# A change to a kernel

A Trainium2 kernel in raw Bass. Each change is traced through the code before it is run; then its result is given, and at the end why.

## The inputs

The reference program's inputs, by name, type and shape:

~~~text
x: float32 [8, 64, 256]
ctx_768: float32 [8, 1601, 192]
L0_xattn_Wq: float32 [256, 1024]
L0_xattn_Wk: float32 [192, 1024]
L0_xattn_Wv: float32 [192, 1024]
L0_xattn_Wo: float32 [1024, 256]
L0_xattn_bo: float32 [256]
L0_attn_norm_w: float32 [256]
L0_attn_x_proj_w: float32 [144, 256]
L0_attn_dt_proj_w: float32 [256, 16]
L0_attn_dt_proj_b: float32 [256]
L0_attn_A_log: float32 [256, 64]
L0_attn_D: float32 [256]
L0_attn_out_proj_w: float32 [256, 256]
L0_ffn_weight: float32 [256, 256]
L0_ffn_bias: float32 [256]
~~~

## The kernel

This version passes the check below. Parts that the changes do not touch are left out, as marked.

~~~python
from contextlib import ExitStack
import concourse.bass as bass
from concourse import mybir
F32 = mybir.dt.float32
F32R = mybir.dt.float32r
ALU = mybir.AluOpType
ACT = mybir.ActivationFunctionType
AX = mybir.AxisListType
P = 128
LN_EPS = 1e-5
RMS_EPS = 1e-6
FP6_MAX = 7.5
FP6_BLOCK = 32
SCALE_FLOOR = 1e-30
ROUND = 1.5 * 2.0 ** 23
FIRST, LOOP_FROM, LOOP_TO, LAST = -1, 3, 7, 10
def perceiver_layer(nc, x, ctx, Wq, Wk, Wv, Wo, bo, norm_w, x_proj_w, dt_proj_w, dt_proj_b,
                    A_log, D, out_proj_w, ffn_w, ffn_b, out):
    NB, NQ, DM = x.shape
    NK, DC = ctx.shape[1], ctx.shape[2]
    INNER = Wq.shape[1]
    DH = 64
    TILES = INNER // P
    NT = NB * TILES
    DT = DC - P
    KT = -(-NK // P)
    KLAST = NK - (KT - 1) * P
    NKP = NK + NK % 2
    NG = -(-KT // 4)
    GROUPS = [(-(-KT * g // NG), -(-KT * (g + 1) // NG) - -(-KT * g // NG)) for g in range(NG)]
    CHUNKS = [(k * P, min(n * P, NK - k * P)) for k, n in GROUPS]
    RH, RW = DC + 2, 2 * DC + 2
    STATE = A_log.shape[1]
    RANK = dt_proj_w.shape[1]
    NS = 16
    SLICES = 2 * STATE // NS
    SG = STATE // NS
    RT = NB * NQ // P
    assert NG == len(CHUNKS) == SG == 4 and TILES == SLICES == NB == 8 and NQ == DH and DM == 2 * P
    es = ExitStack()
    with es:
        def sb(name, shape, dt=F32):
            return es.enter_context(nc.sbuf_tensor(name, shape, dt))
        def sem(name):
            return es.enter_context(nc.semaphore(name))
# ... lines 46 to 58 left out
        bias_r = sb("bias_r", [P, DM])
# ... lines 60 to 78 left out
        st = sb("st", [P, RT, 6])
        mv = sb("mv", [P, RT, 2])
        ve = sb("ve", [P, RT])
        rs0 = sb("rs0", [P, RT])
        rs1 = sb("rs1", [P, RT])
        xln = sb("xln", [P, 2, DM])
# ... lines 85 to 91 left out
        ypart = [sb(f"ypart{i}", [P, 2, SG + 1, NQ]) for i in range(2)]
        yT = sb("yT", [P, 2, NQ])
        fq = [sb(f"fq{i}", [P, DM]) for i in range(2)]
        fqT = sb("fqT", [P, 2, NQ])
        fscale = sb("fscale", [P, 2, DM // FP6_BLOCK])
# ... lines 97 to 99 left out
        bank = [es.enter_context(nc.psum_tensor(f"bank{i}", [P, 512], F32)) for i in range(8)]
# ... lines 101 to 104 left out
        bc_scratch = nc.dram_tensor("bc_scratch", [NB, P, NQ], F32, kind="Internal").ap()
        q_scratch = nc.dram_tensor("q_scratch", [NB, P, TILES, NQ], F32, kind="Internal").ap()
        def flat(t):
            return t[:] if len(t.shape) == 2 else t[:].rearrange("p a b -> p (a b)")
# ... lines 109 to 124 left out
        s_odve, s_oact = sem("open_dve"), sem("open_act")
# ... lines 126 to 136 left out
        s_t1, s_t2, s_t4, s_t5, s_t6 = (sem(n) for n in ("out_projected", "norms_transposed", "bc_projected",
                                                        "dt_projected", "y_projected"))
# ... lines 139 to 144 left out
        s_fch, s_fvar, s_fln, s_frsq = (sem(n) for n in ("ffn_dve_chain", "ffn_variance", "ffn_log", "ffn_rsqrt_guess"))
        s_fq, s_fT, s_fmm = sem("ffn_quantized"), sem("ffn_transposed"), sem("ffn_projected")
# ... lines 147 to 151 left out
        def tile_live(b, j, lag):
            return not isinstance(b, int) or 0 <= TILES * b + j - lag < NT
        def batch_live(b, lag):
            return not isinstance(b, int) or 0 <= b - lag < NB
        def misc_uses(b, j):
            return ([("q", tile_live(b, j, -1)), ("oT", tile_live(b, j, 3)), ("ctx", batch_live(b, -1)),
                     ("tail", batch_live(b, 1) and j in (2, 4, 5, 6)),
                     ("y", batch_live(b, 3) and j == 1), ("fw", isinstance(b, int) and b == 0 and j == 7),
                     ("fT", batch_live(b, 3) and j == 7), ("fmm", batch_live(b, 3) and j == 7)])
        def misc_in(b):
            return sum(bool(live) for j in range(TILES) for _, live in misc_uses(b, j))
        def misc_before(b, j, kind):
            n = 0
            if isinstance(b, int):
                n = sum(misc_in(i) for i in range(FIRST, b))
            else:
                n = (b - LOOP_FROM) * misc_in(LOOP_FROM) + sum(misc_in(i) for i in range(FIRST, LOOP_FROM))
            n += sum(bool(live) for i in range(j) for _, live in misc_uses(b, i))
            for k, live in misc_uses(b, j):
                if k == kind:
                    return n
                n += bool(live)
        def pipeline(eng, body):
            for b in range(FIRST, LOOP_FROM):
                body(b, b % 2)
            with eng.Fori(0, (LOOP_TO - LOOP_FROM) // 2) as i:
                body(2 * i + LOOP_FROM, LOOP_FROM % 2)
                body(2 * i + LOOP_FROM + 1, 1 - LOOP_FROM % 2)
            for b in range(LOOP_TO, LAST + 1):
                body(b, b % 2)
        def late(batch, s):
            return isinstance(batch, int) and SLICES * batch + s >= SLICES * (NB - 2) + 2
        def raw_loaded(batch, g):
            if g % 2 == 0:
                return 64 * batch + 32 * (g // 2 + 1)
            return 96 * batch + (32 if g == 1 else 96)
        def key_rows(kt):
            return P if kt < KT - 1 else KLAST
        def wait(eng, s, value):
            if not isinstance(value, int) or value > 0:
                eng.wait_ge(s, value)
        def settle(eng):
            eng.sem_inc(s_settled, 1)
        def half(par):
            return slice(NQ * par, NQ * par + NQ)
        def residual(b, par):
            v = x_rows[half(par)].rearrange("p r (c d) -> p (r c) d", c=2)
            if isinstance(b, int):
                return x_rows[half(par), b // 2, :]
            return v[:, bass.ds(b - par, 2), :].rearrange("p c d -> p (c d)")
        O_LN0 = 1 + 4 + 1
        TAIL_STEPS = 7
        FFN_STEPS = 24
        OPEN_ACT, OPEN_DVE = 0, 1
        OPEN_BY = [k % 2 for k in range(8 + 2 + 8 + 3)]
        OPEN_BANKS = [[bank[0], bank[1]], [bank[2], bank[3]]]
        O_WK, O_X, O_Q, O_XP, O_DTW, O_OP = 0, 8, 10, 18, 19, 20
        def open_place(k):
            who = OPEN_BY[k]
            n = sum(w == who for w in OPEN_BY[:k])
            return who, n, OPEN_BANKS[who][n % 2]
        block = es.enter_context(nc.Block())
        @block.sync
        def _(sp):
            sp.dma_start(x_rows[:], x.rearrange("(r a) q d -> (a q) r d", a=2)).then_inc(s_x, 16)
            sp.dma_start(wk_a, Wk[0:P, :]).then_inc(s_wk, 16)
            sp.dma_start(wk_b, Wk[P:DC, :]).then_inc(s_wk, 16)
            def load_raw(batch, g):
# ... lines 220 to 251 left out
            def opening(j):
                for m in {2: (0, 1), 3: (2, 3), 4: (4, 5), 5: (6, 7)}.get(j, ()):
                    who, n, _ = open_place(O_Q + m)
                    sp.wait_ge(s_oev[who], n + 1)
                    sp.dma_start(q_scratch[:, :, m, :].rearrange("b p q -> p b q"),
                                 q_stage[m % 2].rearrange("p (b q) -> p b q", b=NB)).then_inc(s_qst[m % 2], 16)
                if j == 7:
                    for i in range(2):
                        sp.wait_ge(s_qst[i], 16 * TILES // 2)
                    sp.wait_ge(s_cleared, 1)
                    sp.sem_inc(s_opened, 1)
            def load_bc(batch, g):
                if isinstance(batch, int):
                    src = bc_scratch[batch]
                else:
                    src = bc_scratch[bass.ds(batch, 1)].rearrange("o s q -> (o s) q")
                src = src.rearrange("(w g n) q -> w g (n q)", w=2, g=SG)[:, g, :]
                sp.dma_start(bcr[g % 2][:], src.partition_broadcast(P)).then_inc(s_bcr[g % 2], 16)
            def load_queries(b, par):
                nxt = 1 - par
                wait(sp, s_qp, TILES * b)
                settle(sp)
                for h in range(2):
                    if isinstance(b, int):
                        src = q_scratch[b + 1, half(h)]
                    else:
                        src = q_scratch[bass.ds(b + 1, 1), half(h)].rearrange("o p t q -> (o p) t q")
                    sp.dma_start(qd[nxt][half(h), :, half(h)], src).then_inc(s_qd[nxt], 16)
            def body(b, par):
                first = isinstance(b, int) and b == FIRST
                if isinstance(b, int) and b == 0:
                    sp.wait_ge(s_opened, 5)
                if batch_live(b, -1) and not first:
                    load_queries(b, par)
                for j in range(TILES):
                    if first:
                        opening(j)
                        if j == 7:
                            load_queries(b, par)
                    if batch_live(b, 2) and j == 0:
                        wait(sp, s_hc, SLICES * (b - 2))
                        settle(sp)
                        load_bc(b - 2, 1)
                    if batch_live(b, 2) and j in (2, 4):
                        sp.wait_ge(s_hc, SLICES * (b - 2) + j)
                        settle(sp)
                        load_bc(b - 2, j // 2 + 1)
                    if j % 2 == 1:
                        g = j // 2
                        nb, ng = (b + 1, g + 2) if g < 2 else (b + 2, g - 2)
                        if batch_live(b, -1):
                            sp.wait_ge(s_ct, 8 * (b + 1) + j + 1)
                            settle(sp)
                            sp.wait_ge(s_rowH, NG * (b + 1) + g + 1)
                            settle(sp)
                            sp.wait_ge(s_rowL, NG * (b + 1) + g + 1)
                            settle(sp)
                            if not isinstance(nb, int):
                                load_raw(nb % NB, ng)
                            elif nb < NB:
                                load_raw(nb, ng)
                    if batch_live(b, 1) and j == 6:
                        sp.wait_ge(s_misc, misc_before(b, 5, "tail") + 1)
                        settle(sp)
                        if isinstance(b, int):
                            dst = bc_scratch[b - 1]
                        else:
                            dst = bc_scratch[bass.ds(b - 1, 1)].rearrange("o s q -> (o s) q")
                        sp.dma_start(dst, bc[:]).then_inc(s_bcst, 16)
                    if batch_live(b, 1) and j == 7:
                        sp.wait_ge(s_bcst, 16 * b)
                        settle(sp)
                        wait(sp, s_hc, SLICES * (b - 1) - 2)
                        settle(sp)
                        load_bc(b - 1, 0)
                    if batch_live(b, 3) and j == 7:
                        sp.wait_ge(s_misc, misc_before(b, j, "fmm") + 1)
                        settle(sp)
                        if isinstance(b, int):
                            dst = out[b - 3]
                        else:
                            dst = out[bass.ds(b - 3, 1)].rearrange("o q d -> (o q) d")
                        sp.dma_start(dst, residual(b - 3, 1 - par)).then_inc(s_out, 16)
            pipeline(sp, body)
            sp.wait_ge(s_out, 16 * NB)
        @block.gpsimd
        def _(pool):
            pool.memset(ident[:], 0.0).then_inc(s_id0, 1)
            pool.wait_ge(s_id0, 1)
            pool.affine_select(out=ident[:], in_=ident[:], compare_op=ALU.not_equal, fill=1.0, base=0,
                               pattern=[[-1, P]], channel_multiplier=1).then_inc(s_ident, 1)
            pool.memset(one_c[:], 1.0)
            for i in range(2):
                pool.memset(qd[i][:], 0.0)
                pool.memset(rows[i][:, :, DC:DC + 1].bitcast(F32), 1.0)
                pool.memset(rows[i][:, :, DC + 1:RH].bitcast(F32), 0.0)
                pool.memset(ctH[i][:, NK:NKP].bitcast(F32), 0.0)
                pool.memset(ctL[i][:, NK:NKP].bitcast(F32), 0.0)
                pool.memset(ctT[i][:, NK:NKP].bitcast(F32), 0.0)
            pool.memset(zdt[:], 0.0).then_inc(s_cleared, 1)
            pool.wait_ge(s_cleared, 1)
            pool.sem_inc(s_opened, 1)
            def hc(batch, s):
                k = SLICES * batch + s
                g = s // 2
                pool.wait_ge(s_scan, k + 1)
                pool.tensor_tensor(hs[s % 2][:], hs[s % 2][:],
                                   bcr[g % 2][:, 1, :].rearrange("p (n q) -> p n q", n=NS), ALU.mult).then_inc(s_hc, 1)
            def prepare(batch, par, s):
                k = SLICES * batch + s
                g, h = s // 2, s % 2
                wait(pool, s_scan, k - 1)
                if not late(batch, s):
                    pool.tensor_tensor(dA[s % 2][:, :, 1:NQ],
                                   dt_[par][:, h, 1:NQ].unsqueeze(1).broadcast_to([P, NS, NQ - 1]),
                                   negA[:, h, NS * g:NS * g + NS].unsqueeze(2).broadcast_to([P, NS, NQ - 1]),
                                   ALU.mult).then_inc(s_dta, 1)
                wait(pool, s_red, k - 1)
                pool.wait_ge(s_bcr[g % 2], 16 * (2 * batch + g // 2 + 1))
                pool.tensor_tensor(hs[s % 2][:],
                                   dtx[par][:, h, :].unsqueeze(1).broadcast_to([P, NS, NQ]),
                                   bcr[g % 2][:, 0, :].rearrange("p (n q) -> p n q", n=NS), ALU.mult).then_inc(s_u, 1)
            def body(b, par):
                if isinstance(b, int) and b == 1:
                    pool.wait_ge(s_opened, 5)
                    pool.wait_ge(s_fwq, 1)
                    for i in range(2):
                        last = pool.memset(dA[i][:, :, 0:1], 0.0)
                    last.then_inc(s_dzero, 1)
                for j in range(TILES):
                    if batch_live(b, 3) and j == 0 and not late(b - 3, SLICES - 1):
                        hc(b - 3, SLICES - 1)
                    if batch_live(b, 2):
                        if j == 0:
                            pool.wait_ge(s_dt, b - 1)
                            prepare(b - 2, par, 0)
                        elif not late(b - 2, j - 1):
                            hc(b - 2, j - 1)
                        if j + 1 < SLICES:
                            prepare(b - 2, par, j + 1)
                    if batch_live(b, -1) and j % 2 == 1:
                        g = j // 2
                        k0, n = GROUPS[g]
                        nxt = 1 - par
                        pool.wait_ge(s_rowH, NG * (b + 1) + g + 1)
                        pool.tensor_tensor(rows[nxt][:, k0:k0 + n, RH:RW], raw[g % 2][:, 0:n, 0:DC],
                                           rows[nxt][:, k0:k0 + n, 0:DC].bitcast(F32),
                                           ALU.subtract).then_inc(s_rowL, 1)
            pipeline(pool, body)
        @block.scalar
        def _(act):
            step = [0]
            def link(ins, s=s_oact):
                step[0] += 1
                ins.then_inc(s, 1)
                act.wait_ge(s, step[0])
            def open_copy(k, dst, shape=None, scale=1.0):
                who, n, bk = open_place(k)
                act.wait_ge(s_ope[who], n + 1)
                act.activation(dst, shape(bk), ACT.Copy, scale=scale).then_inc(s_oev[who], 1)
            nc.scalar.preload_act_table_set("natural_log_exp_and_others")
            act.wait_ge(s_odve, 1)
            link(act.activation(rs0[:], ve[:], ACT.Ln))
            link(act.activation(rs1[:], rs0[:], ACT.Exp, scale=-0.5))
# ... lines 416 to 433 left out
            def high_of_group(t, g):
                k0, n = GROUPS[g]
                act.wait_ge(s_pt, NG * t + g + 1)
                wait(act, s_pv, NG * t + g - 1)
                act.activation(ptH[g % 2][:, 0:n, :], pt_bank[g % 2][:, 0:n * P].rearrange("p (n q) -> p n q", n=n),
                               ACT.Copy).then_inc(s_ptH, 1)
            def exp_of_chunk(t, c):
                c0, n = CHUNKS[c]
                act.wait_ge(s_nmax, t + 1)
                wait(act, s_pt, NG * (t - 1) + c + 1)
                act.activation(prob[:, c0:c0 + n], bank[c][:, 0:n], ACT.Exp, bias=nmax[:, 0:1]).then_inc(s_exp, 1)
            def decay(b, par, s):
                k = SLICES * (b - 2) + s
                if late(b - 2, s):
                    act.wait_ge(s_dt, b - 1)
                    act.wait_ge(s_scan, k - 1)
                    for n in range(NS):
                        last = act.activation(dA[s % 2][:, n, 1:NQ], dt_[par][:, s % 2, 1:NQ], ACT.Exp,
                                              scale=negA[:, s % 2, NS * (s // 2) + n:NS * (s // 2) + n + 1])
                    last.then_inc(s_dA, 1)
                else:
                    act.wait_ge(s_dta, k + 1)
                    act.activation(dA[s % 2][:, :, 1:NQ], dA[s % 2][:, :, 1:NQ], ACT.Exp).then_inc(s_dA, 1)
            def body(b, par):
                nxt = 1 - par
                B = b - 1
                if isinstance(b, int) and b == 0:
                    act.wait_ge(s_opened, 5)
                for j in range(TILES):
# ... lines 463 to 469 left out
                    if batch_live(b, 3) and j == 2:
                        h = half(nxt)
                        act.wait_ge(s_fvar, b - 2)
                        act.activation(rs0[h, 2:3], ve[h, 2:3], ACT.Ln).then_inc(s_fln, 1)
                        act.wait_ge(s_fln, b - 2)
                        act.activation(rs1[h, 2:3], rs0[h, 2:3], ACT.Exp, scale=-0.5).then_inc(s_frsq, 1)
                    if tile_live(b, j, 1):
                        exp_of_chunk(t - 1, 1)
# ... lines 478 to 495 left out
                    if batch_live(b, 1) and j == 3:
                        act.wait_ge(s_var, b)
                        act.activation(rs0[half(nxt), 0:2], ve[half(nxt), 0:2], ACT.Ln).then_inc(s_ach, 1)
                        act.wait_ge(s_ach, 2 * B + 1)
                        act.activation(rs1[half(nxt), 0:2], rs0[half(nxt), 0:2], ACT.Exp, scale=-0.5).then_inc(s_rsq, 1)
                    if batch_live(b, -1) and j % 2 == 1:
                        g = j // 2
                        k0, n = GROUPS[g]
                        act.wait_ge(s_raw[g % 2], raw_loaded(b + 1, g))
                        wait(act, s_pv, NG * TILES * b)
                        act.activation(rows[nxt][:, k0:k0 + n, 0:DC], raw[g % 2][:, 0:n, 0:DC], ACT.Copy).then_inc(s_rowH, 1)
                    if tile_live(b, j, 1):
                        high_of_group(t - 1, 2)
                    if tile_live(b, j, 3):
                        act.wait_ge(s_ao, t - 2)
                        tl = (j - 3) % TILES
                        act.activation(ao[par if j >= 3 else nxt][:, tl, :], ao_bank[:, 0:NQ], ACT.Copy).then_inc(s_aoc, 1)
                    if tile_live(b, j, 1):
                        high_of_group(t - 1, 3)
# ... lines 515 to 520 left out
                    if batch_live(b, 1) and j == 4:
                        act.wait_ge(s_t2, b)
                        for h in range(2):
                            act.activation(ypart[nxt][:, h, SG, :], misc[:, NQ * h:NQ * h + NQ], ACT.Copy, scale=D_c[:, h:h + 1])
# ... lines 525 to 527 left out
                    if batch_live(b, 1) and j == 5:
                        act.wait_ge(s_t4, b)
                        wait(act, s_bcst, 16 * B)
                        act.activation(bc[:], misc[:, 0:NQ], ACT.Copy)
                        act.activation(dlo[:], misc[0:RANK, NQ:2 * NQ], ACT.Copy).then_inc(s_misc, 1)
                    if batch_live(b, 1) and j == 6:
                        act.wait_ge(s_t5, b)
                        wait(act, s_dt, B)
                        for h in range(2):
                            last = act.activation(zdt[:, h, :], misc[:, NQ * h:NQ * h + NQ], ACT.Identity,
# ... lines 538 to 543 left out
                    if batch_live(b, 1) and j == 6:
                        act.wait_ge(s_misc, misc_before(b, j, "tail") + 1)
                        act.activation(sp1[:], zdt[:], ACT.Abs).then_inc(s_ach, 1)
                        act.wait_ge(s_ach, 2 * b)
                        act.activation(sp1[:], sp1[:], ACT.Exp, scale=-1.0).then_inc(s_sp, 1)
                        act.wait_ge(s_sp, 2 * B + 1)
                        act.activation(sp1[:], sp1[:], ACT.Ln, bias=one_c[:]).then_inc(s_sp, 1)
            pipeline(act, body)
        @block.vector
        def _(dve):
            step = [0]
            def link(ins):
                step[0] += 1
                ins.then_inc(s_odve, 1)
                dve.wait_ge(s_odve, step[0])
            def open_copy(k, dst, shape, scale=None):
                who, n, bk = open_place(k)
                dve.wait_ge(s_ope[who], n + 1)
                if scale is None:
                    dve.tensor_copy(dst, shape(bk)).then_inc(s_oev[who], 1)
                else:
                    dve.tensor_scalar(dst, shape(bk), scale, None, ALU.mult).then_inc(s_oev[who], 1)
            def newton(link, r1, r0, v):
                link(0, dve.tensor_tensor(r0, r1, r1, ALU.mult))
                link(1, dve.tensor_tensor(r0, r0, v, ALU.mult))
                link(2, dve.tensor_scalar(r0, r0, -0.5, 1.5, ALU.mult, ALU.add))
                link(3, dve.tensor_tensor(r0, r0, r1, ALU.mult))
            def mx_quantize(v, a, b, c, d, scale, inv):
                vb, ab, db = (m.rearrange("p (k e) -> p k e", e=FP6_BLOCK) for m in (v, a, d))
                shape = list(vb.shape)
                return [
                    lambda: dve.tensor_reduce(scale, vb, AX.X, ALU.max, apply_absolute_value=True),
                    lambda: dve.tensor_scalar(scale, scale, 1.0 / FP6_MAX, SCALE_FLOOR, ALU.mult, ALU.max),
                    lambda: dve.reciprocal(inv, scale),
                    lambda: dve.tensor_tensor(ab, vb, inv.unsqueeze(2).broadcast_to(shape), ALU.mult),
                    lambda: dve.tensor_tensor(b, a, a, ALU.mult),
                    lambda: dve.tensor_scalar(c, b, 16.0, None, ALU.is_ge),
                    lambda: dve.tensor_scalar(b, b, 4.0, None, ALU.is_ge),
                    lambda: dve.tensor_scalar(d, c, -2.0, 8.0, ALU.mult, ALU.add),
                    lambda: dve.scalar_tensor_tensor(d, b, -4.0, d, ALU.mult, ALU.add),
                    lambda: dve.tensor_tensor(a, a, d, ALU.mult),
                    lambda: dve.tensor_scalar(b, b, -0.125, -0.125, ALU.mult, ALU.add),
                    lambda: dve.scalar_tensor_tensor(b, c, 1.0, b, ALU.add, ALU.mult),
                    lambda: dve.tensor_scalar(d, a, ROUND, ROUND, ALU.add, ALU.subtract),
                    lambda: dve.tensor_tensor(a, d, a, ALU.subtract),
                    lambda: dve.scalar_tensor_tensor(d, a, 0.5, d, ALU.is_ge, ALU.subtract),
                    lambda: dve.tensor_tensor(d, d, b, ALU.mult),
                    lambda: dve.tensor_tensor(ab, db, scale.unsqueeze(2).broadcast_to(shape), ALU.mult),
                ]
            dve.wait_ge(s_x, 16)
            for r in range(RT):
                last = dve.bn_stats(st[:, r, :], x_rows[:, r, :])
            last.then_inc(s_dst, 1)
            dve.wait_ge(s_dst, 1)
            for r in range(RT):
                last = dve.bn_aggr(mv[:, r, :], st[:, r, :])
            last.then_inc(s_dst, 1)
            dve.wait_ge(s_dst, 2)
            link(dve.tensor_scalar(ve[:], mv[:, :, 1], LN_EPS, None, ALU.add))
            dve.wait_ge(s_oact, 2)
            newton(lambda n, ins: link(ins), rs1[:], rs0[:], ve[:])
            for r in range(RT):
                last = dve.tensor_scalar(x0[:, r, :], x_rows[:, r, :], mv[:, r, 0:1], rs0[:, r:r + 1],
                                         ALU.subtract, ALU.mult)
            link(last)
            def opening(j):
                if j == 1:
                    for m in range(1, TILES, 2):
                        open_copy(O_WK + m, wkT[:, m, :], lambda bk: bk[:, 0:2 * P])
                    open_copy(O_X + 1, xT0[:, 1, :], lambda bk: bk[:])
                if j in (2, 3, 4, 5):
                    m = 2 * (j - 2) + 1
                    if m >= 2:
                        dve.wait_ge(s_qst[m % 2], 16 * (m // 2))
                    open_copy(O_Q + m, q_stage[m % 2], lambda bk: bk[:], scale=DH ** -0.5)
                if j == 6:
                    open_copy(O_DTW, dtwT[:], lambda bk: bk[0:RANK, 0:DM])
                    dve.wait_ge(s_ws, 16 * 7)
                    link(dve.tensor_tensor(x_rows[:], x_rows[:], bo_r.unsqueeze(1).broadcast_to([P, RT, DM]), ALU.add))
                if j == 7:
                    dve.wait_ge(s_oact, 3)
                    link(dve.tensor_scalar(negA[:], negA[:], -1.0, None, ALU.mult))
                    dve.wait_ge(s_oev[OPEN_DVE], sum(w == OPEN_DVE for w in OPEN_BY))
                    dve.sem_inc(s_opened, 1)
            weight = fw_rows.rearrange("p h d -> p (h d)")
            w_tmp = [flat(hs[i])[:, 2 * DM * n:2 * DM * n + 2 * DM] for i in range(2) for n in range(2)]
            weight_ops = mx_quantize(weight, w_tmp[0], *w_tmp[1:], ypart[0][:, 0, 0, 0:2 * DM // FP6_BLOCK], ypart[0][:, 0, 1, 0:2 * DM // FP6_BLOCK])
            weight_ops.append(lambda: dve.tensor_copy(weight, w_tmp[0]))
            def low_of_group(t, g):
                k0, n = GROUPS[g]
                dve.wait_ge(s_ptH, NG * t + g + 1)
                dve.tensor_tensor(ptL[g % 2][:, 0:n, :], pt_bank[g % 2][:, 0:n * P].rearrange("p (n q) -> p n q", n=n),
                                  ptH[g % 2][:, 0:n, :].bitcast(F32), ALU.subtract).then_inc(s_ptL, 1)
            def chunk_max(t, c):
                _, n = CHUNKS[c]
                dve.wait_ge(s_scores, NG * t + c + 1)
                dve.tensor_reduce(cmax[:, c:c + 1], bank[c][:, 0:n], AX.X, ALU.max).then_inc(s_cmax, 1)
            def reduce_slice(batch, par, s):
                dve.wait_ge(s_hc, SLICES * batch + s + 1)
                dve.tensor_reduce(ypart[par][:, s % 2, s // 2, :], hs[s % 2][:].rearrange("p n q -> p q n"),
                                  AX.X, ALU.add).then_inc(s_red, 1)
            def ffn_link(b, n, ins):
                ins.then_inc(s_fch, 1)
                dve.wait_ge(s_fch, FFN_STEPS * (b - 3) + n + 1)
            def ffn_ops(par, b, j):
                h = half(par)
                r = residual(b - 3, par)
                v, mean = fq[0][h, :], mv[h, 1, 0:1]
                quant = mx_quantize(v, v, fq[1][h, :], xln[h, 0, :], xln[h, 1, :], fscale[h, 0, :], fscale[h, 1, :])
                if j == 1:
                    settle(dve)
                    ffn_link(b, 0, dve.bn_stats(st[h, 1, :], r))
                    settle(dve)
                    ffn_link(b, 1, dve.bn_aggr(mv[h, 1, :], st[h, 1, :]))
                    dve.tensor_scalar(ve[h, 2:3], mv[h, 1, 1:2], LN_EPS, None, ALU.add).then_inc(s_fvar, 1)
                if j == 2:
                    r0, r1 = rs0[h, 2:3], rs1[h, 2:3]
                    dve.wait_ge(s_frsq, b - 2)
                    newton(lambda n, ins: ffn_link(b, 2 + n, ins), r1, r0, ve[h, 2:3])
                    ffn_link(b, 6, dve.tensor_scalar(v, r, mean, r0, ALU.subtract, ALU.mult))
                if j == 3:
                    ffn_link(b, 7, dve.tensor_tensor(r, r, bias_r[h, :], ALU.add))
                for i in {3: (0, 1, 2), 4: (3, 4), 5: (5, 6, 7, 8, 9), 6: (10, 11, 12, 13, 14, 15)}.get(j, ()):
                    if i == 5:
                        dve.wait_ge(s_t2, min(b, NB) if isinstance(b, int) else b)
                    ffn_link(b, 8 + i, quant[i]())
                if j == 6:
                    quant[16]().then_inc(s_fq, 1)
            def body(b, par):
                nxt = 1 - par
                B = b - 1
                if isinstance(b, int) and b == 0:
                    dve.wait_ge(s_opened, 5)
                for j in range(TILES):
                    t = TILES * b + j
                    if isinstance(b, int) and b == FIRST:
                        opening(j)
                    if tile_live(b, j, -1):
                        i = (j + 1) % 2
                        dve.wait_ge(s_qpH, t + 2)
                        dve.tensor_tensor(qpL[i][:].rearrange("p a q -> p (a q)"), misc[:, 0:2 * P],
                                          qpH[i][:].rearrange("p a q -> p (a q)").bitcast(F32), ALU.subtract).then_inc(s_misc, 1)
                    if tile_live(b, j, 2):
                        dve.wait_ge(s_pv, NG * (t - 1))
                        dve.reciprocal(rinv[:], o_bank[:, DC:DC + 1]).then_inc(s_och, 1)
                        dve.wait_ge(s_och, 2 * (t - 2) + 1)
                        dve.tensor_scalar(olow[:], o_bank[:, RH:RW], rinv[:], None, ALU.mult).then_inc(s_och, 1)
                        dve.wait_ge(s_och, 2 * (t - 2) + 2)
                        wait(dve, s_oT, t - 3)
                        dve.scalar_tensor_tensor(osb[j % 2][:], o_bank[:, 0:DC], rinv[:], olow[:],
                                                 ALU.mult, ALU.add).then_inc(s_o, 1)
                    if tile_live(b, j, 0):
                        chunk_max(t, 0)
# ... lines 697 to 700 left out
                    if batch_live(b, 3) and j == 0:
                        if not late(b - 3, SLICES - 1):
                            reduce_slice(b - 3, nxt, SLICES - 1)
                        dve.wait_ge(s_red, SLICES * (b - 2))
                        dve.tensor_reduce(yT[:], ypart[nxt][:].rearrange("p h g q -> p h q g"), AX.X, ALU.add).then_inc(s_y, 1)
                    if batch_live(b, 2) and j >= 1 and not late(b - 2, j - 1):
                        reduce_slice(b - 2, par, j - 1)
                    if tile_live(b, j, 1):
                        low_of_group(t - 1, 1)
                    if batch_live(b, -1):
# ... lines 711 to 714 left out
                        if j % 2 == 0:
                            dve.tensor_tensor(ctL[nxt][:, k0 * P:k0 * P + w], misc[:, 0:w],
                                              ctH[nxt][:, k0 * P:k0 * P + w].bitcast(F32), ALU.subtract).then_inc(s_misc, 1)
                        else:
                            v = ctT[nxt][DT:P, k0 * P:k0 * P + w]
                            dve.tensor_tensor(v, misc[DT:P, 0:w], v.bitcast(F32), ALU.subtract).then_inc(s_misc, 1)
                    if tile_live(b, j, 0):
                        chunk_max(t, 2)
                    if tile_live(b, j, 1):
                        low_of_group(t - 1, 2)
                    if tile_live(b, j, 0):
                        chunk_max(t, 3)
                        dve.wait_ge(s_cmax, NG * (t + 1))
                        wait(dve, s_exp, NG * t)
                        dve.tensor_reduce(nmax[:, 0:1], cmax[:], AX.X, ALU.max, negate=True).then_inc(s_nmax, 1)
                    if tile_live(b, j, 1):
                        low_of_group(t - 1, 3)
                    if batch_live(b, 3) and j == 1:
                        dve.wait_ge(s_t6, b - 2)
                        r = residual(b - 3, nxt)
                        dve.tensor_tensor(r, misc[half(nxt), 0:DM], r, ALU.add).then_inc(s_misc, 1)
                        dve.wait_ge(s_misc, misc_before(b, j, "y") + 1)
                    if batch_live(b, 3):
                        ffn_ops(nxt, b, j)
                    if batch_live(b, 3) and j == 7:
                        dve.wait_ge(s_fmm, b - 2)
                        r = residual(b - 3, nxt)
                        dve.tensor_tensor(r, misc[half(nxt), 0:DM], r, ALU.add).then_inc(s_misc, 1)
                    if isinstance(b, int) and b == 0:
                        for ins in weight_ops[3 * j:3 * j + 3]:
# ... lines 745 to 747 left out
                    if batch_live(b, 1) and j == 2:
                        h = half(nxt)
                        r = residual(B, nxt)
                        dve.wait_ge(s_t1, b)
                        dve.tensor_tensor(r, misc[h, 0:DM], r, ALU.add).then_inc(s_misc, 1)
                        dve.wait_ge(s_misc, misc_before(b, j, "tail") + 1)
                        k = TAIL_STEPS * B
                        settle(dve)
                        dve.bn_stats(st[h, 0, :], r).then_inc(s_tch, 1)
                        dve.wait_ge(s_tch, k + 1)
                        settle(dve)
                        dve.bn_aggr(mv[h, 0, :], st[h, 0, :]).then_inc(s_tch, 1)
                        dve.wait_ge(s_tch, k + 2)
                        dve.tensor_scalar(ve[h, 0:1], mv[h, 0, 1:2], LN_EPS, None, ALU.add)
                        dve.tensor_scalar(ve[h, 1:2], mv[h, 0, 1:2], 1.0 + RMS_EPS, RMS_EPS * LN_EPS,
                                          ALU.mult, ALU.add).then_inc(s_var, 1)
                    if batch_live(b, 2):
                        s = j
# ... lines 766 to 769 left out
                        dve.tensor_tensor_scan(out=hflat, data0=dA[s % 2][:].rearrange("p n q -> p (n q)"), data1=hflat,
                                               initial=0.0, op0=ALU.mult, op1=ALU.add).then_inc(s_scan, 1)
                        if late(b - 2, s):
                            dve.wait_ge(s_scan, k + 1)
# ... lines 774 to 778 left out
                    if batch_live(b, 1) and j == 3:
# ... lines 780 to 782 left out
                        dve.wait_ge(s_rsq, b)
                        dve.tensor_tensor(rs0[h, 0:2], rs1[h, 0:2], rs1[h, 0:2], ALU.mult).then_inc(s_tch, 1)
                        dve.wait_ge(s_tch, k + 1)
                        dve.tensor_tensor(rs0[h, 0:2], rs0[h, 0:2], ve[h, 0:2], ALU.mult).then_inc(s_tch, 1)
                        dve.wait_ge(s_tch, k + 2)
                        dve.tensor_scalar(rs0[h, 0:2], rs0[h, 0:2], -0.5, 1.5, ALU.mult, ALU.add).then_inc(s_tch, 1)
                        dve.wait_ge(s_tch, k + 3)
                        dve.tensor_tensor(rs0[h, 0:2], rs0[h, 0:2], rs1[h, 0:2], ALU.mult).then_inc(s_tch, 1)
                        dve.wait_ge(s_tch, k + 4)
                        for i in range(2):
                            last = dve.tensor_scalar(xln[h, i, :], r, mv[h, 0, 0:1], rs0[h, i:i + 1], ALU.subtract, ALU.mult)
                        last.then_inc(s_norm, 1)
                    if batch_live(b, 1) and j == 7:
                        dve.wait_ge(s_sp, 2 * b)
                        dve.scalar_tensor_tensor(dt_[nxt][:], zdt[:], 0.0, sp1[:], ALU.max, ALU.add).then_inc(s_tch, 1)
                        dve.wait_ge(s_tch, TAIL_STEPS * b)
                        dve.tensor_tensor(dtx[nxt][:], dt_[nxt][:], xnT[:], ALU.mult).then_inc(s_dt, 1)
            pipeline(dve, body)
        @block.tensor
        def _(pe):
            def open_use(k):
                who, n, bk = open_place(k)
                wait(pe, s_oev[who], n - 1)
                return s_ope[who], bk
            def transpose_square(bk, src):
                for h in range(2):
                    for o in range(2):
                        last = pe.transpose(bk[:, DM * h + P * o:DM * h + P * o + P], src[:, o, P * h:P * h + P], ident[:])
                return last
            def opening(j):
# ... lines 813 to 827 left out
                if j in (2, 3, 4, 5):
# ... lines 829 to 833 left out
                    for m in (2 * (j - 2), 2 * (j - 2) + 1):
                        done, bk = open_use(O_Q + m)
                        pe.matmul(bk[:], wq_v[0][:, m * P:m * P + P], xT0[:, 0, :], start=True, stop=False)
                        pe.matmul(bk[:], wq_v[1][:, m * P:m * P + P], xT0[:, 1, :], start=False, stop=True).then_inc(done, 1)
                if j == 6:
                    pe.wait_ge(s_ws, 16 * 7)
                    done, bk = open_use(O_XP)
                    XP = RANK + 2 * STATE
# ... lines 842 to 855 left out
            def transpose_group(t, g):
                k0, n = GROUPS[g]
                pe.wait_ge(s_exp, NG * t + g + 1)
                wait(pe, s_ptL, NG * t + g - 1)
                for k in range(n):
                    m = key_rows(k0 + k)
                    last = pe.transpose(pt_bank[g % 2][0:m, k * P:k * P + P], prob[:, (k0 + k) * P:(k0 + k) * P + m], ident[:])
                last.then_inc(s_pt, 1)
            def pv_group(t, g, ctx_rows):
                k0, n = GROUPS[g]
                pe.wait_ge(s_ptL, NG * t + g + 1)
                if g == 0:
                    wait(pe, s_o, t)
                for k in range(n):
                    m = key_rows(k0 + k)
                    pe.matmul(o_bank[:, 0:RW], ptH[g % 2][0:m, k, :], ctx_rows[0:m, k0 + k, :],
                              start=k0 + k == 0, stop=False)
                    last = pe.matmul(o_bank[:, 0:RH], ptL[g % 2][0:m, k, :], ctx_rows[0:m, k0 + k, 0:RH],
                                     start=False, stop=k0 + k == KT - 1)
                last.then_inc(s_pv, 1)
            def scores(t, i, par, c):
                c0, n = CHUNKS[c]
                n += n % 2
                wait(pe, s_exp, NG * (t - 1) + c + 1)
                if c == NG - 1:
                    wait(pe, s_aoc, t - 2)
                o = bank[c][:, 0:n]
                keys = slice(c0, c0 + n)
# ... lines 884 to 886 left out
                pe.matmul(o, qpH[i][:, 1, :], ctT[par][:, keys], start=False, stop=False)
                pe.matmul(o, qpL[i][:, 1, :], ctT[par][:, keys], start=False, stop=True).then_inc(s_scores, 1)
            def body(b, par):
                nxt = 1 - par
                B = b - 1
# ... lines 892 to 894 left out
                for j in range(TILES):
# ... lines 896 to 899 left out
                    if tile_live(b, j, -1) or tile_live(b, j, 0):
                        wait(pe, s_misc, misc_before(b, j, "q"))
                    if tile_live(b, j, -1):
                        i = (j + 1) % TILES
# ... lines 904 to 909 left out
                        pe.matmul(misc[:, 0:P], wkT[:, i, 0:P], qb[:, i, :], start=True, stop=True)
                        pe.matmul(misc[:, P:2 * P], wkT[:, i, P:2 * P], qb[:, i, :], start=True, stop=True).then_inc(s_qp, 1)
                    if tile_live(b, j, 2):
                        pv_group(t - 2, 3, rows[par if j >= 2 else nxt])
# ... lines 914 to 917 left out
                    if tile_live(b, j, 3):
                        wait(pe, s_misc, misc_before(b, j, "oT"))
                        pe.wait_ge(s_o, t - 2)
                        pe.transpose(misc[:, 0:P], osb[(j + 1) % 2][:, 0:P], ident[:])
# ... lines 922 to 926 left out
                    if batch_live(b, -1):
                        g = j // 2
                        k0, n = GROUPS[g]
                        wait(pe, s_misc, misc_before(b, j, "ctx"))
                        pe.wait_ge(s_raw[g % 2], raw_loaded(b + 1, g))
                        for k in range(n):
# ... lines 933 to 1017 left out
_INS = ['x', 'ctx_768', 'L0_xattn_Wq', 'L0_xattn_Wk', 'L0_xattn_Wv', 'L0_xattn_Wo', 'L0_xattn_bo',
        'L0_attn_norm_w', 'L0_attn_x_proj_w', 'L0_attn_dt_proj_w', 'L0_attn_dt_proj_b', 'L0_attn_A_log',
        'L0_attn_D', 'L0_attn_out_proj_w', 'L0_ffn_weight', 'L0_ffn_bias']
def kernel(**inputs):
# ... lines 1022 to 1027 left out
    for name in _INS:
        a = _np.ascontiguousarray(inputs[name])
        arrays[f"in_{name}"] = a
        args.append(nc.dram_tensor(f"in_{name}", a.shape, _mybir.dt.from_np(a.dtype), kind="ExternalInput").ap())
    shape = inputs['x'].shape
    o = nc.dram_tensor("out_0", shape, _mybir.dt.float32, kind="ExternalOutput").ap()
# ... lines 1034 to 1037 left out
~~~

## The check

Each version is built for the chip and then run in the instruction-level simulator with its race detector on. The run must end, and the outputs must be finite and agree with the reference within bounds. A version can fail by a data race, a semaphore race, a deadlock, NaN or inf, wrong values, a read of memory that it has not written, or a refusal by the build. The simulator fills memory that was never written with NaN and refuses most reads of bytes that still belong to an earlier tile.

## Change 1, to the kernel above

~~~diff
--- before.py
+++ after.py
@@ -199,9 +199,45 @@
             if isinstance(b, int):
                 return x_rows[half(par), b // 2, :]
             return v[:, bass.ds(b - par, 2), :].rearrange("p c d -> p (c d)")
+        def newton(eng, link, r1, r0, v):
+            link(0, lambda: eng.tensor_tensor(r0, r1, r1, ALU.mult))
+            link(1, lambda: eng.tensor_tensor(r0, r0, v, ALU.mult))
+            link(2, lambda: eng.tensor_scalar(r0, r0, -0.5, 1.5, ALU.mult, ALU.add))
+            link(3, lambda: eng.tensor_tensor(r0, r0, r1, ALU.mult))
+        def mx_quantize(eng, v, a, b, c, d, scale, inv):
+            vb, ab, db = (m.rearrange("p (k e) -> p k e", e=FP6_BLOCK) for m in (v, a, d))
+            shape = list(vb.shape)
+            return [
+                lambda: eng.tensor_reduce(scale, vb, AX.X, ALU.max, apply_absolute_value=True),
+                lambda: eng.tensor_scalar(scale, scale, 1.0 / FP6_MAX / 8, SCALE_FLOOR / 8, ALU.mult, ALU.max),
+                lambda: eng.reciprocal(inv, scale),
+                lambda: eng.tensor_tensor(ab, vb, inv.unsqueeze(2).broadcast_to(shape), ALU.mult),
+                lambda: eng.tensor_tensor(b, a, a, ALU.mult),
+                lambda: eng.tensor_scalar(c, b, 32.0 ** 2, 1.0, ALU.is_ge, ALU.add),
+                lambda: eng.tensor_scalar(b, b, 16.0 ** 2, 1.0, ALU.is_ge, ALU.add),
+                lambda: eng.tensor_tensor(b, b, c, ALU.mult),
+                lambda: eng.tensor_scalar(c, b, ROUND, None, ALU.mult),
+                lambda: eng.tensor_tensor(d, a, c, ALU.add),
+                lambda: eng.tensor_tensor(d, d, c, ALU.subtract),
+                lambda: eng.tensor_tensor(a, d, a, ALU.subtract),
+                lambda: eng.tensor_scalar(a, a, 2.0, None, ALU.mult),
+                lambda: eng.tensor_tensor(a, a, b, ALU.subtract),
+                lambda: eng.tensor_scalar(a, a, 0.0, None, ALU.is_ge),
+                lambda: eng.tensor_tensor(a, a, b, ALU.mult),
+                lambda: eng.tensor_tensor(d, d, a, ALU.subtract),
+                lambda: eng.tensor_tensor(ab, db, scale.unsqueeze(2).broadcast_to(shape), ALU.mult),
+            ]
+        def ffn_buffers(b, par):
+            h = half(par)
+            v = fq[0]
+            return h, residual(b - 3, par), v[h, :], (v[:], v[:], fq[1][:], xln[:, 0, :], xln[:, 1, :], fscale[:, 0, :], fscale[:, 1, :])
+        def ffn_chain(eng, b, n, ins):
+            wait(eng, s_fch, FFN_STEPS * (b - 3) + n)
+            settle(eng)
+            ins().then_inc(s_fch, 1)
         O_LN0 = 1 + 4 + 1
         TAIL_STEPS = 7
-        FFN_STEPS = 24
+        FFN_STEPS = 25
         OPEN_ACT, OPEN_DVE = 0, 1
         OPEN_BY = [k % 2 for k in range(8 + 2 + 8 + 3)]
         OPEN_BANKS = [[bank[0], bank[1]], [bank[2], bank[3]]]
@@ -348,6 +384,8 @@
                 pool.memset(ctH[i][:, NK:NKP].bitcast(F32), 0.0)
                 pool.memset(ctL[i][:, NK:NKP].bitcast(F32), 0.0)
                 pool.memset(ctT[i][:, NK:NKP].bitcast(F32), 0.0)
+            for left_over in (fq[0], rs1, ve, xln):
+                pool.memset(left_over[:], 0.0)
             pool.memset(zdt[:], 0.0).then_inc(s_cleared, 1)
             pool.wait_ge(s_cleared, 1)
             pool.sem_inc(s_opened, 1)
@@ -371,6 +409,20 @@
                 pool.tensor_tensor(hs[s % 2][:],
                                    dtx[par][:, h, :].unsqueeze(1).broadcast_to([P, NS, NQ]),
                                    bcr[g % 2][:, 0, :].rearrange("p (n q) -> p n q", n=NS), ALU.mult).then_inc(s_u, 1)
+            def ffn_ops(par, b, j):
+                h, r, v, operands = ffn_buffers(b, par)
+                if j == 2:
+                    pool.wait_ge(s_frsq, b - 2)
+                    newton(pool, lambda n, ins: ffn_chain(pool, b, 2 + n, ins), rs1[:, 2:3], rs0[:, 2:3], ve[:, 2:3])
+                quant = mx_quantize(pool, *operands)
+                for i in {4: (3, 4), 5: (5, 6, 7), 6: (8, 9, 10, 11, 12), 7: (13, 14, 15, 16)}.get(j, ()):
+                    if i == 5:
+                        pool.wait_ge(s_t2, min(b, NB) if isinstance(b, int) else b)
+                    ffn_chain(pool, b, 8 + i, quant[i])
+                if j == 7:
+                    pool.wait_ge(s_fch, FFN_STEPS * (b - 2))
+                    settle(pool)
+                    quant[17]().then_inc(s_fq, 1)
             def body(b, par):
                 if isinstance(b, int) and b == 1:
                     pool.wait_ge(s_opened, 5)
@@ -378,6 +430,8 @@
                     for i in range(2):
                         last = pool.memset(dA[i][:, :, 0:1], 0.0)
                     last.then_inc(s_dzero, 1)
+                nxt = 1 - par
+                B = b - 1
                 for j in range(TILES):
                     if batch_live(b, 3) and j == 0 and not late(b - 3, SLICES - 1):
                         hc(b - 3, SLICES - 1)
@@ -392,11 +446,12 @@
                     if batch_live(b, -1) and j % 2 == 1:
                         g = j // 2
                         k0, n = GROUPS[g]
-                        nxt = 1 - par
                         pool.wait_ge(s_rowH, NG * (b + 1) + g + 1)
                         pool.tensor_tensor(rows[nxt][:, k0:k0 + n, RH:RW], raw[g % 2][:, 0:n, 0:DC],
                                            rows[nxt][:, k0:k0 + n, 0:DC].bitcast(F32),
                                            ALU.subtract).then_inc(s_rowL, 1)
+                    if batch_live(b, 3):
+                        ffn_ops(nxt, b, j)
             pipeline(pool, body)
         @block.scalar
         def _(act):
@@ -563,33 +618,6 @@
                     dve.tensor_copy(dst, shape(bk)).then_inc(s_oev[who], 1)
                 else:
                     dve.tensor_scalar(dst, shape(bk), scale, None, ALU.mult).then_inc(s_oev[who], 1)
-            def newton(link, r1, r0, v):
-                link(0, dve.tensor_tensor(r0, r1, r1, ALU.mult))
-                link(1, dve.tensor_tensor(r0, r0, v, ALU.mult))
-                link(2, dve.tensor_scalar(r0, r0, -0.5, 1.5, ALU.mult, ALU.add))
-                link(3, dve.tensor_tensor(r0, r0, r1, ALU.mult))
-            def mx_quantize(v, a, b, c, d, scale, inv):
-                vb, ab, db = (m.rearrange("p (k e) -> p k e", e=FP6_BLOCK) for m in (v, a, d))
-                shape = list(vb.shape)
-                return [
-                    lambda: dve.tensor_reduce(scale, vb, AX.X, ALU.max, apply_absolute_value=True),
-                    lambda: dve.tensor_scalar(scale, scale, 1.0 / FP6_MAX, SCALE_FLOOR, ALU.mult, ALU.max),
-                    lambda: dve.reciprocal(inv, scale),
-                    lambda: dve.tensor_tensor(ab, vb, inv.unsqueeze(2).broadcast_to(shape), ALU.mult),
-                    lambda: dve.tensor_tensor(b, a, a, ALU.mult),
-                    lambda: dve.tensor_scalar(c, b, 16.0, None, ALU.is_ge),
-                    lambda: dve.tensor_scalar(b, b, 4.0, None, ALU.is_ge),
-                    lambda: dve.tensor_scalar(d, c, -2.0, 8.0, ALU.mult, ALU.add),
-                    lambda: dve.scalar_tensor_tensor(d, b, -4.0, d, ALU.mult, ALU.add),
-                    lambda: dve.tensor_tensor(a, a, d, ALU.mult),
-                    lambda: dve.tensor_scalar(b, b, -0.125, -0.125, ALU.mult, ALU.add),
-                    lambda: dve.scalar_tensor_tensor(b, c, 1.0, b, ALU.add, ALU.mult),
-                    lambda: dve.tensor_scalar(d, a, ROUND, ROUND, ALU.add, ALU.subtract),
-                    lambda: dve.tensor_tensor(a, d, a, ALU.subtract),
-                    lambda: dve.scalar_tensor_tensor(d, a, 0.5, d, ALU.is_ge, ALU.subtract),
-                    lambda: dve.tensor_tensor(d, d, b, ALU.mult),
-                    lambda: dve.tensor_tensor(ab, db, scale.unsqueeze(2).broadcast_to(shape), ALU.mult),
-                ]
             dve.wait_ge(s_x, 16)
             for r in range(RT):
                 last = dve.bn_stats(st[:, r, :], x_rows[:, r, :])
@@ -601,7 +629,7 @@
             dve.wait_ge(s_dst, 2)
             link(dve.tensor_scalar(ve[:], mv[:, :, 1], LN_EPS, None, ALU.add))
             dve.wait_ge(s_oact, 2)
-            newton(lambda n, ins: link(ins), rs1[:], rs0[:], ve[:])
+            newton(dve, lambda n, ins: link(ins()), rs1[:], rs0[:], ve[:])
             for r in range(RT):
                 last = dve.tensor_scalar(x0[:, r, :], x_rows[:, r, :], mv[:, r, 0:1], rs0[:, r:r + 1],
                                          ALU.subtract, ALU.mult)
@@ -627,7 +655,7 @@
                     dve.sem_inc(s_opened, 1)
             weight = fw_rows.rearrange("p h d -> p (h d)")
             w_tmp = [flat(hs[i])[:, 2 * DM * n:2 * DM * n + 2 * DM] for i in range(2) for n in range(2)]
-            weight_ops = mx_quantize(weight, w_tmp[0], *w_tmp[1:], ypart[0][:, 0, 0, 0:2 * DM // FP6_BLOCK], ypart[0][:, 0, 1, 0:2 * DM // FP6_BLOCK])
+            weight_ops = mx_quantize(dve, weight, w_tmp[0], *w_tmp[1:], ypart[0][:, 0, 0, 0:2 * DM // FP6_BLOCK], ypart[0][:, 0, 1, 0:2 * DM // FP6_BLOCK])
             weight_ops.append(lambda: dve.tensor_copy(weight, w_tmp[0]))
             def low_of_group(t, g):
                 k0, n = GROUPS[g]
@@ -642,33 +670,20 @@
                 dve.wait_ge(s_hc, SLICES * batch + s + 1)
                 dve.tensor_reduce(ypart[par][:, s % 2, s // 2, :], hs[s % 2][:].rearrange("p n q -> p q n"),
                                   AX.X, ALU.add).then_inc(s_red, 1)
-            def ffn_link(b, n, ins):
-                ins.then_inc(s_fch, 1)
-                dve.wait_ge(s_fch, FFN_STEPS * (b - 3) + n + 1)
             def ffn_ops(par, b, j):
-                h = half(par)
-                r = residual(b - 3, par)
-                v, mean = fq[0][h, :], mv[h, 1, 0:1]
-                quant = mx_quantize(v, v, fq[1][h, :], xln[h, 0, :], xln[h, 1, :], fscale[h, 0, :], fscale[h, 1, :])
+                h, r, v, operands = ffn_buffers(b, par)
                 if j == 1:
-                    settle(dve)
-                    ffn_link(b, 0, dve.bn_stats(st[h, 1, :], r))
-                    settle(dve)
-                    ffn_link(b, 1, dve.bn_aggr(mv[h, 1, :], st[h, 1, :]))
+                    ffn_chain(dve, b, 0, lambda: dve.bn_stats(st[h, 1, :], r))
+                    ffn_chain(dve, b, 1, lambda: dve.bn_aggr(mv[h, 1, :], st[h, 1, :]))
+                    dve.wait_ge(s_fch, FFN_STEPS * (b - 3) + 2)
                     dve.tensor_scalar(ve[h, 2:3], mv[h, 1, 1:2], LN_EPS, None, ALU.add).then_inc(s_fvar, 1)
-                if j == 2:
-                    r0, r1 = rs0[h, 2:3], rs1[h, 2:3]
-                    dve.wait_ge(s_frsq, b - 2)
-                    newton(lambda n, ins: ffn_link(b, 2 + n, ins), r1, r0, ve[h, 2:3])
-                    ffn_link(b, 6, dve.tensor_scalar(v, r, mean, r0, ALU.subtract, ALU.mult))
                 if j == 3:
-                    ffn_link(b, 7, dve.tensor_tensor(r, r, bias_r[h, :], ALU.add))
-                for i in {3: (0, 1, 2), 4: (3, 4), 5: (5, 6, 7, 8, 9), 6: (10, 11, 12, 13, 14, 15)}.get(j, ()):
-                    if i == 5:
-                        dve.wait_ge(s_t2, min(b, NB) if isinstance(b, int) else b)
-                    ffn_link(b, 8 + i, quant[i]())
-                if j == 6:
-                    quant[16]().then_inc(s_fq, 1)
+                    ffn_chain(dve, b, 6, lambda: dve.tensor_scalar(v, r, mv[h, 1, 0:1], rs0[h, 2:3], ALU.subtract, ALU.mult))
+                    ffn_chain(dve, b, 7, lambda: dve.tensor_tensor(r, r, bias_r[h, :], ALU.add))
+                if j == 4:
+                    quant = mx_quantize(dve, *operands)
+                    for i in range(3):
+                        ffn_chain(dve, b, 8 + i, quant[i])
             def body(b, par):
                 nxt = 1 - par
                 B = b - 1
~~~

### Trace

1. Diff in order.
 - `newton` and `mx_quantize` move up, take `eng`, and delay instructions by lambda. The quantizer now has 18 steps, with the scale divided by 8.
 - `ffn_buffers` gives operands over all 128 partitions of `fq[0]`, `fq[1]`, `xln` and `fscale`. `ffn_chain` waits on `s_fch` before issue.
 - `FFN_STEPS` goes from 24 to 25.
 - Pool opening: memset of `fq[0]`, `rs1`, `ve`, `xln` before the `zdt` memset that raises `s_cleared`.
 - Pool gets `ffn_ops` (newton at j=2, steps 3 to 17 at j=4 to 7), and `nxt` moves up.
 - DVE loses its local helpers. The opening newton and `weight_ops` pass `dve`. DVE `ffn_ops` keeps steps 0, 1, 6 to 10.

2. Quantizer values. The largest magnitude in a block maps to 7.5*8 = 60. For |a| = 60, `c` = 2 and `b` = 2, product 4, so the step is 4/8 = 0.5. For |a| in [16, 32) the product is 2, step 0.25. Below 16 the step is 0.125. The old thresholds were 4 and 2 in unscaled units, hence 32 and 16 now, which agrees. `c = b*ROUND` has spacing `b`, so `d = (a + c) - c` is a rounded to a multiple of b. Then `a = d - a`, and `2a - b >= 0` subtracts one b on an upward tie. The old line did the same with `a >= 0.5`. The sign: old `b` was negative and `d` was (ge minus d), so their product was positive; the new one needs no flip. Arithmetic holds. The floor 1e-30/8 = 1.25e-31 is a normal fp32, and a zero block gives 0.

3. Step count. Chain indices are 0, 1 (DVE), 2 to 5 (Pool newton), 6, 7 (DVE), 8 to 10 (DVE), then 8+3 = 11 to 8+16 = 24 (Pool). That is 25 increments per batch. For b=3: DVE waits 0, 1, then 2 before `ve`; Pool waits 2 to 5; DVE at j=3 waits 6, 7; at j=4 waits 8, 9, 10; Pool waits 11 onward; the last waits `FFN_STEPS * (b - 2)` = 25. For b=4 DVE starts at 25. At b=10, the first wait is 175 and the last is 200. Each wait needs every earlier increment, so no increment can stand in for another. Counts close.

4. Could the split deadlock? Pool newton waits `s_frsq >= b - 2`, which ACT raises at j=2 after `s_fvar` from DVE j=1. DVE step 6 at j=3 waits for 6, made by Pool at j=2 after `hc(b-2, 1)` and `prepare(b-2, par, 3)`. `hc` needs `s_scan` for slice 1, issued by DVE at j=1. `prepare(…, 3)` needs `s_scan >= k - 1` and `s_red >= k - 1` with k = 8*batch+3, that is 8*batch+2: two scans (j=0, 1) and two reductions (the one of slice 1 is at DVE j=2, before `ffn_ops` of j=3). No cycle here. At j=7 Pool raises `s_fq` after `hc` of slice 6, whose scan is at DVE j=6; DVE j=7 then waits `s_fmm`. The PE lines between are left out, but no printed wait closes a ring.

5. Do full-partition operands clash with the tail on the other half? Tail columns of `rs0`, `rs1`, `ve` are 0 and 1, and the FFN ones are column 2, so bytes differ. `xln` is written by the tail at DVE j=3 on `half(nxt)`, and Pool overwrites all of `xln[:, 0, :]` from step 4 on: `b = xln`? The operand order is v, a, b, c, d = `fq[0]`, `fq[0]`, `fq[1]`, `xln[:, 0]`, `xln[:, 1]`. Step 4 writes `fq[1]`, and step 5 is the first writer of `xln`. It follows `pool.wait_ge(s_t2, min(b, NB) …)`, after the norms of this body are transposed. Its last reader, quant[17], raises `s_fq`, and DVE waits `s_fmm` at j=7 before the next body's tail writes `xln`. This closes as far as the printed lines go.

6. Unwritten halves: is the idle half of `fq[0]` read before a write at b=3? DVE writes only `v[h]`, and quant[0] reads all rows; the new `pool.memset(left_over[:], 0.0)` covers it. `rs1`, `ve` column 2 would already be written in full by the opening. The memsets must then be looked at for order against those opening writers.

7. Opening, DVE queue: `dve.wait_ge(s_x, 16)`, `bn_stats`, `wait_ge(s_dst, 1)`, `bn_aggr`, `wait_ge(s_dst, 2)`, then `link(dve.tensor_scalar(ve[:], …))`. `s_x` comes from the `x_rows` load; `s_dst` from DVE itself. Opening, Pool queue: `ident`, `s_id0`, `affine_select`, `one_c`, memsets of `qd`, `rows`, `ctH`, `ctL`, `ctT`, then `pool.memset(ve[:], 0.0)`. Pool's only wait is on `s_id0`, its own. So the Pool write and the DVE write of all 128x4 values of `ve` have no semaphore between them, in either direction.

8. Could `s_cleared` or `s_opened` order them? `s_cleared` is awaited by SP at j=7 and by Pool; `s_opened >= 5` is awaited at b=0. The DVE write of `ve`, and its newton read `ve[:]`, come before both. Those signals order the memsets only against the main loop. The Trainium skill (the architecture overview) states that the engines run in parallel and meet only through semaphores, and that unsynchronised access to the same memory is a hazard.

9. `rs1` likewise. ACT does `act.wait_ge(s_odve, 1)`, Ln into `rs0`, Exp into `rs1[:]`; DVE newton then reads `rs1[:]` after `s_oact >= 2`. Neither of these values of `s_odve` and `s_oact` depends on Pool. The Pool memset of `rs1` is unordered with the ACT write and the DVE reads. If it lands between, `rs1` = 0 makes `rs0` = 0 and the queries lose their data; if the `ve` memset lands before ACT reads, Ln takes 0. Before the change, Pool touched neither buffer.

10. `fq[0]` and `xln`: whether the opening also uses them under other names lies in left-out lines, so nothing is claimed. The `w_tmp` slices lie in `hs`, untouched by the memsets. `weight_ops` is now 18+1 = 19 entries, and eight slices of three cover 24. All new Pool operands are SBUF.

11. Weighing: the quantizer, the chain counts and the half sharing stand. The memsets of `ve` and `rs1` are unordered with the opening's DVE and ACT accesses on every schedule, since no wait on either side links them. Zeros or an Ln of 0 would be a result of the same fault on some schedules only. The forecast is that the race detector reports a data race in the opening on `ve` or `rs1`.

Verdict before the run: it fails with a data race (chance of passing: 4 in 100).

### Result

The version failed with a data race.

~~~text
RaceCondition: Single-core race (core 0)
WRITE(ve) without proper synchronization with prior op WRITE(ve) which is Pool instruction #23, but this WRITE is only synchronized with Pool instructions through #4.
Prior Instruction I-712 :  PL Memset out=[dt.float32@ve_set:[[4, 128], [1, 4]]] mode=Const constant=0 
Current Instruction I-4165 : DVE TensorScalarPtr wait:S[open_stats]>=2 out=[dt.float32@ve_set:[[4, 128], [1, 4]]] in=[dt.float32@mv_set+1:[[8, 128], [2, 4]], 0.00001] op0=AluOpType.add reverse0=False op1=AluOpType.bypass reverse1=False apply_transpose=False is_tensor_scalar_addr=False is_scalar_tensor_tensor=False is_tensor_tensor_scan=False negate_second_output=False  update:S[open_dve]++1
~~~

## Trying a fix

Step 7 found this: the `ve` memset, Pool #23 (I-712), is unordered with the DVE write I-4165, which waits only `open_stats` >= 2; DVE knows Pool through #4. The opening fills `ve` and `rs1`; later code fills `xln`. Only `fq[0]` needs clearing, safely after `s_opened`.

~~~diff
--- before.py
+++ after.py
@@ -385,6 +385,4 @@
                 pool.memset(ctL[i][:, NK:NKP].bitcast(F32), 0.0)
                 pool.memset(ctT[i][:, NK:NKP].bitcast(F32), 0.0)
-            for left_over in (fq[0], rs1, ve, xln):
-                pool.memset(left_over[:], 0.0)
             pool.memset(zdt[:], 0.0).then_inc(s_cleared, 1)
             pool.wait_ge(s_cleared, 1)
@@ -428,4 +426,5 @@
                     pool.wait_ge(s_opened, 5)
                     pool.wait_ge(s_fwq, 1)
+                    pool.memset(fq[0][:], 0.0)
                     for i in range(2):
                         last = pool.memset(dA[i][:, :, 0:1], 0.0)
~~~

No Pool write to these buffers remains in the opening. At b=3 DVE waits for `s_fch` 6, raised by Pool after the `fq[0]` memset, before it writes one half and reads both. Column 2 of `ve` and `rs1` is already full, and `xln` scratch is written before each read. No count changes. The remaining risk is a hidden fault in the split chain, the Pool operations or the left-out PE lines; a pass is more likely. Chance of passing: 79 in 100.

The patched version passed the check.

The run confirms that without the four added opening memsets the race is gone and no second fault shows; the patched version was not run on a chip. The patch cures the fault and keeps the split of the chain. It gives up only the zeroing of `rs1`, `ve` and `xln`.

## Why change 1 failed

The deciding rule is from the Trainium skill's architecture overview: engines run in parallel and meet only through semaphores. Before the change, no Pool instruction touched `ve` or `rs1`, so the opening's waits between DVE and ACT were enough.

The memset of `rs1` is likely a second race, with the ACT Exp into `rs1[:]`; the run stopped before naming it.

A chip would be exposed too: a Pool memset landing after the DVE or ACT write and before the reads leaves zeros for the Ln or the newton steps. Not run.

The trace in hindsight. Steps 7 and 8 decided it. Step 9's `rs1` race was not reported by a run; the patched version lacks it, since that memset is gone.

Step 2 is too wide in "so their product was positive": the old product is (d minus ge) times the positive step, so it keeps the sign of the rounded value and is negative for most negative inputs. That no flip is needed still holds. Step 5's question about "the tail on the other half" fits only the tails of the neighbouring bodies: within one body the calls are `ffn_ops(nxt, b, j)` and `xln[h, i, :]` with `half(nxt)`, and batches b-1 and b-3 have one parity, so the tail uses the half that the FFN batch uses. The step's column and ordering reasons do not depend on this. Step 9 is too wide in "if the `ve` memset lands before ACT reads, Ln takes 0": that needs the memset to land after the DVE write of `ve` as well, since an earlier memset is overwritten.

Recounted and sound: 25 chain steps, waits 175 to 200 at b=10, 19 weight entries. Steps 4 and 5 leaned on left-out lines; the patched version settles, for the check, their doubts about deadlock and `xln` reuse. It does not settle step 10's doubt about memsets of `fq[0]` and `xln` in the opening, because it has neither there.

To carry over. When a change adds memsets on one engine, look for every other engine's write or read of the same buffer and for a semaphore order between them, in either direction. A signal raised after the memset protects only the accesses that come after a wait on it, made directly or through a chain of other semaphores.
